# A change to a kernel

A Trainium2 kernel in Tile for eight cores. Each change is traced through the code before it is run; then its result is given, and at the end why.

## The inputs

From the reference program:

~~~python
kernel_name = 'mk_decoder_postln_d1_seqx_r4_97d4a1'
~~~

The reference program's inputs, by name, type and shape, before any split over the cores:

~~~text
x: bfloat16 [32, 128, 1024]
ctx_4096: bfloat16 [32, 128, 1024]
L0_attn_wq: bfloat16 [1024, 1024]
L0_attn_wk: bfloat16 [256, 1024]
L0_attn_wv: bfloat16 [256, 1024]
L0_attn_wo: bfloat16 [1024, 1024]
L0_xattn_weight: bfloat16 [128, 128, 3]
L0_ffn_A: bfloat16 [8, 16, 1024]
L0_ffn_B: bfloat16 [8, 1024, 16]
L0_ffn_Wr: bfloat16 [8, 1024]
L0_ffn_br: bfloat16 [8]
~~~

## The kernel

This version passes the check below.

~~~python
import math
import ml_dtypes
import numpy as np
from concourse import bass, mybir
from concourse.libnrt import PhysicalAddress, logical_to_physical_core_id
from concourse.kernels.custom_comms.operand import get_peer_info
B8 = ("core_a", "core_b", "hbm")
BF = mybir.dt.bfloat16
F32 = mybir.dt.float32
I32 = mybir.dt.int32
ACT = mybir.ActivationFunctionType
ALU = mybir.AluOpType
AX = mybir.AxisListType
ENG = mybir.EngineType
NB = 4
D = 1024
LN_EPS = 1e-5
COS_EPS = 1e-8
SCALE = 1.0 / math.sqrt(32.0)
HUGE = 3e38
SAFE = 1e18
G_BUFS = 14
def input_shard_spec():
    return {"x": (B8, None, None), "ctx_4096": (B8, None, None)}
def phys_of(logical):
    return PhysicalAddress.from_phys(logical_to_physical_core_id(logical))
def host_tables():
    ident = np.eye(128, dtype=np.float32)
    rot = np.zeros((128, 128), np.float32)
    for h in range(4):
        for d in range(16):
            rot[h * 32 + d, h * 32 + d + 16] = -1.0
            rot[h * 32 + d + 16, h * 32 + d] = 1.0
    up = np.arange(128)[None, :] >= np.arange(128)[:, None]
    mask_qk = np.where(up.T, HUGE, -HUGE).astype(np.float32)
    onehot = np.zeros((128, 64), np.float32)
    onehot[:, 31] = 1.0
    ones = np.ones((128, 128), np.float32)
    bf = np.concatenate([ident, rot.T, rot, mask_qk, ones, onehot], axis=1)
    inv = 1.0 / 10000.0 ** (np.arange(0, 32, 2, dtype=np.float32) / 32)
    fr = np.arange(128, dtype=np.float32)[:, None] * inv[None, :]
    emb = np.concatenate([fr, fr], axis=-1).T
    cs = np.concatenate([np.tile(np.cos(emb), (4, 1)), np.tile(np.sin(emb), (4, 1))], axis=1)
    return np.ascontiguousarray(bf.astype(ml_dtypes.bfloat16)), np.ascontiguousarray(cs.astype(np.float32))
def kernel(tc, ins, outs):
    nc = tc.nc
    x, ctx = ins["x"], ins["ctx_4096"]
    wq, wk, wv, wo = (ins["L0_attn_w" + s] for s in "qkvo")
    xw = ins["L0_xattn_weight"]
    fA, fB, fW, fb = (ins["L0_ffn_" + s] for s in ("A", "B", "Wr", "br"))
    out = outs[0]
    nc.scalar.preload_act_table_set("natural_log_exp_and_others")
    bf_np, cs_np = host_tables()
    bf_dram = nc.inline_tensor(bf_np, name="tab_bf")
    cs_dram = nc.inline_tensor(cs_np, name="tab_cs")
    with (
        tc.sbuf_pool(name="keep", bufs=1) as keep,
        tc.sbuf_pool(name="work", bufs=1) as work,
        tc.sbuf_pool(name="tiny", bufs=8) as tiny,
        tc.tile_pool(name="dram", bufs=1, space=bass.MemoryType.DRAM) as dram,
        tc.psum_pool(name="ps", bufs=1) as ps,
    ):
        replay = []
        def small(name):
            return ps.tile([128, 512], F32, tag="ol" if replay else "y", bufs=2 if replay else 4, name=name)
        def smallb(name):
            return ps.tile([128, 8, 128], BF, tag="y", bufs=4, name=name)
        def side(name, dtype=F32):
            return ps.tile([128, 512] if dtype == F32 else [128, 8, 128], dtype, tag="ol", bufs=2, name=name)
        def bank(name):
            return ps.tile([128, 512], F32, tag="sc", bufs=2, name=name)
        gath = [dram.tile([7, 128, D], BF, name=f"gath{b}") for b in range(NB)]
        wr16 = dram.tile([16, D], BF, name="wr16")
        rnd = dram.tile([NB * D + 1], F32, name="rnd")
        simd = dram.tile([2, NB * D + 4], BF, name="simd")
        x_sb = keep.tile([128, NB, D], BF, name="x_sb")
        xT = keep.tile([128, 8, 512], BF, name="xT")
        wkT = keep.tile([128, 8, 256], BF, name="wkT")
        wvT = keep.tile([128, 8, 256], BF, name="wvT")
        wqT = keep.tile([128, 8, 2, 4, 128], BF, name="wqT")
        woT = keep.tile([128, 2, 4, D], BF, name="woT")
        kT = keep.tile([128, 2, 2, 512], BF, name="kT")
        V = keep.tile([128, NB, 256], BF, name="V")
        t1 = keep.tile([128, 2, 4, 512], BF, name="t1")
        t2 = keep.tile([128, 2, 4, 512], BF, name="t2")
        attnT = keep.tile([128, 2, 4, 512], BF, name="attnT")
        S = keep.tile([128, 3, NB, D], BF, name="S")
        AT = keep.tile([128, 8, 144], BF, name="AT")
        Bt = keep.tile([128, 128, 8], BF, name="Bt")
        Wc = keep.tile([128, 3, 128], BF, name="Wc")
        brow = keep.tile([1, 8], BF, name="brow")
        tb = keep.tile([128, 704], BF, name="tb")
        cs = keep.tile([128, 256], F32, name="cs")
        minus_half = keep.tile([128, 1], F32, name="minus_half")
        acc = keep.tile([128, NB, 12], F32, name="acc")
        flags = [keep.tile([1, 1], I32, name=f"flag{g}") for g in range(2)]
        x1 = [keep.tile([128, D], BF, name=f"x1_{b}") for b in range(NB)]
        x2 = [keep.tile([128, D], BF, name=f"x2_{b}") for b in range(NB)]
        ot = [keep.tile([128, D], BF, name=f"ot_{b}") for b in range(NB)]
        loT = [keep.tile([128, 128], BF, name=f"loT_{b}") for b in range(NB)]
        ident, rotT, rot, mask_qk, ones = (tb[:, i * 128:(i + 1) * 128] for i in range(5))
        onehot = tb[:, 640:704]
        cosb = cs[:, 0:128].unsqueeze(1).to_broadcast([128, 4, 128])
        sinb = cs[:, 128:256].unsqueeze(1).to_broadcast([128, 4, 128])
        def v4(ap):
            return ap.rearrange("p (b s) -> p b s", b=4)
        def bsl(b):
            return slice(b * 128, (b + 1) * 128)
        junk = keep.tile([128, 512], BF, name="junk")
        nc.vector.memset(junk[:], 0.0)
        nc.vector.memset(minus_half[:], -0.5)
        nc.sync.dma_start(out=tb[:, 0:128], in_=bf_dram[:, 0:128])
        for b in range(NB):
            nc.sync.dma_start(out=x_sb[:, b, :], in_=x[b, :, :])
        p = ps.tile([128, 512], F32, tag="ol", bufs=2, name="warm")
        for _ in range(9):
            nc.tensor.matmul(p[:], junk[:, 0:128], junk[:], start=True, stop=True)
        for c in range(2):
            nc.sync.dma_start_transpose(wkT[:, :, bsl(c)], wk[bsl(c), :])
        wq_parts = []
        def load_wq(c):
            for r in range(4):
                t = work.tile([128, D], BF, tag="g", bufs=G_BUFS, name="wqn")
                nc.sync.dma_start_transpose(t[:].rearrange("p (i o) -> p i o", i=8), wq[bsl(c * 4 + r), :])
                wq_parts.append(t)
        nc.sync.dma_start(out=cs[:], in_=cs_dram[:, :])
        nc.sync.dma_start(out=tb[:, 128:704], in_=bf_dram[:, 128:704])
        load_wq(0)
        for c in range(2):
            nc.sync.dma_start_transpose(wvT[:, :, bsl(c)], wv[bsl(c), :])
        e = [work.tile([128, D], BF, tag="g", bufs=G_BUFS, name=f"cx{b}") for b in range(NB)]
        for b in range(NB):
            nc.sync.dma_start(out=e[b][:], in_=ctx[b, :, :])
        load_wq(1)
        for t in range(8):
            nc.sync.dma_start_transpose(woT[:, :, :, bsl(t)].rearrange("p c r o -> p (c r) o"), wo[bsl(t), :])
        xwn = work.tile([128, 128, 3], BF, name="xwn")
        nc.sync.dma_start(out=xwn[:], in_=xw[:, :, :])
        nc.sync.dma_start(out=brow[:], in_=fb[:].unsqueeze(0))
        for i in range(2):
            nc.sync.dma_start(out=wr16[i * 8:(i + 1) * 8, :], in_=fW[:, :])
        bn = work.tile([128, 8, 8, 16], BF, name="bn")
        nc.sync.dma_start(out=bn[:].rearrange("p h o r -> p h (o r)"),
                          in_=fB[:, :, :].rearrange("h (p o) r -> p h (o r)", o=8))
        nc.sync.dma_start_transpose(AT[:, :, 0:128], fA[:, :, :].rearrange("h r d -> (h r) d"))
        nc.sync.dma_start_transpose(AT[:, :, 128:144], wr16[:, :])
        for b in range(NB):
            p = smallb("xp")
            for i in range(8):
                nc.tensor.transpose(p[:, i, :], x_sb[:, b, bsl(i)], ident)
            (nc.scalar.copy if b % 2 else nc.vector.tensor_copy)(xT[:, :, bsl(b)], p[:])
        kps = []
        for c in range(2):
            p = small("kp")
            for i in range(8):
                nc.tensor.matmul(p[:], wkT[:, i, bsl(c)], xT[:, i, :], start=(i == 0), stop=(i == 7))
            kc = work.tile([128, 512], BF, tag="kc", bufs=2, name="kc")
            ks = work.tile([128, 512], BF, tag="ks", bufs=2, name="ks")
            nc.vector.tensor_mul(v4(kc[:]), v4(p[:]), cosb)
            nc.vector.tensor_mul(v4(ks[:]), v4(p[:]), sinb)
            kps.append((kc, ks))
        for c in range(2):
            kc, ks = kps[c]
            p1, p2 = small("k1"), small("k2")
            nc.tensor.matmul(p1[:], ident, kc[:], start=True, stop=False)
            nc.tensor.matmul(p1[:], rotT, ks[:], start=False, stop=True)
            nc.scalar.copy(kT[:, 0, c, :], p1[:])
            nc.tensor.matmul(p2[:], rot, kc[:], start=True, stop=False)
            nc.tensor.matmul(p2[:], ident, ks[:], start=False, stop=True)
            nc.scalar.copy(kT[:, 1, c, :], p2[:])
        def v_proj(b):
            p = small("vp")
            for i in range(8):
                nc.tensor.matmul(p[:, 0:256], xT[:, i, bsl(b)], wvT[:, i, :], start=(i == 0), stop=(i == 7))
            nc.scalar.copy(V[:, b, :], p[:, 0:256])
        def keep_warm(n):
            p = ps.tile([128, 512], F32, tag="ol", bufs=2, name="warm")
            for _ in range(n):
                nc.tensor.matmul(p[:], junk[:, 0:128], junk[:], start=True, stop=True)
        def q_proj(c, g):
            p = small("qp")
            for i in range(8):
                nc.tensor.matmul(p[:], wqT[:, i, c, g, :], xT[:, i, :], start=(i == 0), stop=(i == 7))
            nc.vector.tensor_mul(v4(t1[:, c, g, :]), v4(p[:]), cosb)
            nc.vector.tensor_mul(v4(t2[:, c, g, :]), v4(p[:]), sinb)
        def q_perm(c):
            for r in range(4):
                nc.vector.tensor_copy(wqT[:, :, c, :, r * 32:(r + 1) * 32],
                                      wq_parts[c * 4 + r][:].rearrange("p (i g d) -> p i g d", i=8, g=4))
        q_perm(0)
        for g in range(4):
            q_proj(0, g)
        probs = {}
        def att_scores(c, b, h):
            P = work.tile([128, 2, 4, 128], BF, tag="P", bufs=4, name="P")
            for j in range(2):
                r = h * 2 + j
                rs = slice(r * 32, (r + 1) * 32)
                sc = bank("sc")
                for v, t in ((0, t1), (1, t2)):
                    nc.tensor.matmul(v4(sc[:]), kT[rs, v, c, bsl(b)], t[rs, c, :, bsl(b)], start=(v == 0), stop=(v == 1))
                i = c * 4 + r
                nc.scalar.activation(P[:, j].rearrange("p g q -> p (g q)"), sc[:], ACT.Exp, scale=SCALE,
                                     accum_out=acc[:, b, i:i + 1])
                nc.gpsimd.affine_select(out=P[:, j], in_=P[:, j], pattern=[[0, 4], [1, 128]], compare_op=ALU.is_ge,
                                        fill=0.0, base=0, channel_multiplier=-1)
            probs[c, b, h] = P
        def att_values(c, b, h):
            P = probs.pop((c, b, h))
            ol = ps.tile([128, 2, 2, 128], F32, tag="ol", bufs=2, name="ol")
            for u in (1, 0):
                for j in range(2):
                    hv = (c * 4 + h * 2 + j) * 32
                    lhs = ones[:, 0:32] if u else V[:, b, hv:hv + 32]
                    for g in range(4):
                        nc.tensor.matmul(ol[g * 32:(g + 1) * 32, u, j, :], lhs, P[:, j, g, :],
                                         start=True, stop=True)
            lr = work.tile([128, 2, 128], F32, tag="lr", bufs=2, name="lr")
            nc.scalar.activation(lr[:], ol[:, 1], ACT.Ln)
            rr = work.tile([128, 2, 128], F32, tag="rr", bufs=2, name="rr")
            nc.scalar.activation(rr[:], lr[:], ACT.Exp, scale=-1.0, accum_out=acc[:, b, 8 + c * 2 + h:9 + c * 2 + h])
            nc.vector.tensor_mul(attnT[:, c, h * 2:h * 2 + 2, bsl(b)], ol[:, 0], rr[:])
        def attention_true_max(c, b):
            bs = bsl(b)
            ol = bank("olm")
            for r in range(4):
                rs = slice(r * 32, (r + 1) * 32)
                hv = (c * 4 + r) * 32
                s = side("sm")
                for g in range(4):
                    for v, t in ((0, t1), (1, t2)):
                        nc.tensor.matmul(s[:, bsl(g)], t[rs, c, g, bs], kT[rs, v, c, bs], start=(v == 0), stop=(v == 1))
                sm = work.tile([128, 4, 128], F32, tag="sm", name="sm")
                nc.vector.tensor_tensor(sm[:], v4(s[:]), mask_qk.unsqueeze(1).to_broadcast([128, 4, 128]), ALU.min)
                m = tiny.tile([128, 4], F32, tag="m", name="m")
                nc.vector.tensor_reduce(m[:], sm[:], axis=AX.X, op=ALU.max)
                nm = tiny.tile([128, 4], F32, tag="nmx", name="nmx")
                nc.vector.tensor_scalar(nm[:], m[:], -SCALE, None, ALU.mult)
                pm = work.tile([128, 4, 128], BF, tag="P", bufs=4, name="pm")
                z = tiny.tile([128, 4], F32, tag="zx", name="zx")
                for g in range(4):
                    nc.scalar.activation(pm[:, g, :], sm[:, g, :], ACT.Exp, bias=nm[:, g:g + 1], scale=SCALE,
                                         accum_out=z[:, g:g + 1])
                rz = tiny.tile([128, 4], F32, tag="rzx", name="rzx")
                nc.vector.reciprocal(rz[:], z[:])
                nc.vector.tensor_mul(pm[:], pm[:], rz[:].unsqueeze(2).to_broadcast([128, 4, 128]))
                pt = side("pt", BF)
                for g in range(4):
                    nc.tensor.transpose(pt[:, g, :], pm[:, g, :], ident)
                pts = work.tile([128, 512], BF, tag="ks", bufs=2, name="pts")
                nc.vector.tensor_copy(v4(pts[:]), pt[:, 0:4, :])
                for g in range(4):
                    nc.tensor.matmul(ol[g * 32:(g + 1) * 32, bsl(r)], V[:, b, hv:hv + 32], pts[:, bsl(g)],
                                     start=True, stop=True)
            nc.vector.tensor_copy(attnT[:, c, :, bs], v4(ol[:]))
        live = {}
        def stats(key, h):
            d = live[key]
            if "st" not in d:
                d["st"] = tiny.tile([128, 2, 6], F32, tag="st", name="st")
            nc.vector.bn_stats(d["st"][:, h, :], d["y"][h][:])
        def norm_scale(key):
            d = live[key]
            mv = tiny.tile([128, 2], F32, tag="mv", name="mv")
            nc.vector.bn_aggr(mv[:], d["st"][:])
            rs = tiny.tile([128, 1], F32, tag="rs", name="rs")
            lv = tiny.tile([128, 1], F32, tag="lv", name="lv")
            nc.vector.tensor_scalar(lv[:], mv[:, 1:2], LN_EPS, None, ALU.add)
            nc.gpsimd.tensor_tensor(rs[:], lv[:], minus_half[:], ALU.pow)
            d["mv"], d["rs"] = mv, rs
        def norm_apply(key, dst):
            d = live.pop(key)
            mv, rs, y = d["mv"], d["rs"], d["y"]
            nb = tiny.tile([128, 1], F32, tag="nb", name="nb")
            nc.vector.tensor_scalar(nb[:], mv[:, 0:1], rs[:], -1.0, ALU.mult, ALU.mult)
            nc.vector.tensor_scalar(dst[:, 0:512], y[0][:], mv[:, 0:1], rs[:], ALU.subtract, ALU.mult)
            nc.scalar.activation(dst[:, 512:1024], y[1][:], ACT.Identity, bias=nb[:], scale=rs[:])
        def stage_a(b, step):
            key = ("A", b)
            if step in "xy":
                h = "xy".index(step)
                d = live.setdefault(key, {"y": []})
                if h == 1:
                    stats(key, 0)
                if len(d["y"]) == h:
                    d["y"].append(small("y1"))
                y = d["y"][h]
                hs = slice(h * 512, (h + 1) * 512)
                nc.tensor.matmul(y[:], ident, x_sb[:, b, hs], start=True, stop=False)
                for i in range(8):
                    nc.tensor.matmul(y[:], attnT[:, i // 4, i % 4, bsl(b)], woT[:, i // 4, i % 4, hs],
                                     start=False, stop=(i == 7))
            elif step == "m":
                stats(key, 1)
                norm_scale(key)
            else:
                norm_apply(key, x1[b])
        def stage_b(b, step):
            key = ("B", b)
            if step == "x":
                if key not in live:
                    y = [small("y2a"), small("y2b")]
                    g = [work.tile([128, D], BF, tag="g", bufs=G_BUFS, name=f"g{k}") for k in range(3)]
                    live[key] = {"y": y, "g": g}
                y, g = live[key]["y"], live[key]["g"]
                nc.vector.tensor_mul(g[1][:], x1[b][:], S[:, 1, b, :])
                for h in range(2):
                    hs = slice(h * 512, (h + 1) * 512)
                    nc.tensor.matmul(y[h][:], ident, x1[b][:, hs], start=True, stop=False)
                for h in range(2):
                    hs = slice(h * 512, (h + 1) * 512)
                    nc.tensor.matmul(y[h][:], Wc[:, 1, :], g[1][:, hs], start=False, stop=False)
                for k in (0, 2):
                    nc.vector.tensor_mul(g[k][:], x1[b][:], S[:, k, b, :])
            elif step == "y":
                y, g = live[key]["y"], live[key]["g"]
                for h in range(2):
                    a0 = 1 if h == 0 else 0
                    a1 = 512 if h == 0 else 511
                    nc.tensor.matmul(y[h][:, a0:512], Wc[:, 0, :], g[0][:, h * 512 + a0 - 1:h * 512 + 511],
                                     start=False, stop=False)
                    nc.tensor.matmul(y[h][:, 0:a1], Wc[:, 2, :], g[2][:, h * 512 + 1:h * 512 + 1 + a1],
                                     start=False, stop=True)
            elif step == "m":
                stats(key, 0)
                stats(key, 1)
                norm_scale(key)
            else:
                norm_apply(key, x2[b])
        def stage_c(b, step):
            key = ("C", b)
            if step == "x":
                p = side("x2p", BF)
                for i in range(8):
                    nc.tensor.transpose(p[:, i, :], x2[b][:, bsl(i)], ident)
                if key not in live:
                    live[key] = work.tile([128, D], BF, tag="g", bufs=G_BUFS, name="x2T")
                x2T = live[key]
                nc.vector.tensor_copy(x2T[:].rearrange("p (i s) -> p i s", i=8), p[:])
            elif step == "y":
                x2T = live[key]
                f = side("f1")
                for i in range(8):
                    nc.tensor.matmul(f[:, 0:136], x2T[:, bsl(i)], AT[:, i, 0:136], start=(i == 0), stop=False)
                nc.tensor.matmul(f[:, 128:136], ones[0:1, :], brow[:], start=False, stop=True)
                nm = tiny.tile([128, 1], F32, tag="nm", name="nm")
                nc.vector.tensor_reduce(nm[:], f[:, 128:136], axis=AX.X, op=ALU.max, negate=True)
                ex = tiny.tile([128, 8], F32, tag="ex", name="ex")
                z = tiny.tile([128, 1], F32, tag="z", name="z")
                nc.scalar.activation(ex[:], f[:, 128:136], ACT.Exp, bias=nm[:], accum_out=z[:])
                live[key] = f, ex, z
            else:
                f, ex, z = live.pop(key)
                rz = tiny.tile([128, 1], F32, tag="rz", name="rz")
                nc.vector.reciprocal(rz[:], z[:])
                sx = tiny.tile([128, 8], F32, tag="sx", name="sx")
                nc.vector.tensor_scalar(sx[:], ex[:], rz[:], 16.0, ALU.mult, ALU.mult)
                lo_ = work.tile([128, 8, 16], BF, tag="lo", bufs=2, name="lo")
                nc.vector.tensor_mul(lo_[:], f[:, 0:128].rearrange("p (h r) -> p h r", h=8),
                                     sx[:].unsqueeze(2).to_broadcast([128, 8, 16]))
                p = side("lop", BF)
                nc.tensor.transpose(p[:, 0, :], lo_[:].rearrange("p h r -> p (h r)"), ident)
                nc.vector.tensor_copy(loT[b][:], p[:, 0, :])
        def stage_e(b, step):
            key = ("E", b)
            if step == "x":
                if key not in live:
                    live[key] = {"y": [small("y3a"), small("y3b")] if b == NB - 1 else [bank("y3a"), bank("y3b")]}
                y = live[key]["y"]
                for h in range(2):
                    hs = slice(h * 512, (h + 1) * 512)
                    nc.tensor.matmul(y[h][:], ident, x2[b][:, hs], start=True, stop=False)
                for h in range(2):
                    hs = slice(h * 512, (h + 1) * 512)
                    nc.tensor.matmul(y[h][:], loT[b][:], Bt[:].rearrange("p a b -> p (a b)")[:, hs],
                                     start=False, stop=True)
            elif step == "m":
                stats(key, 0)
                stats(key, 1)
                norm_scale(key)
            else:
                norm_apply(key, ot[b])
        def guard(group):
            n = NB // 2
            lm = tiny.tile([128, 1], F32, tag="lm", name="lm")
            nc.vector.tensor_reduce(lm[:], acc[:, group * n:(group + 1) * n, :], axis=AX.XY, op=ALU.max)
            bad = tiny.tile([128, 1], BF, tag="bad", name="bad")
            nc.vector.tensor_scalar(bad[:], lm[:], SAFE, None, ALU.is_gt)
            pf = ps.tile([128, 512], F32, tag="ol", bufs=2, name="pf")
            nc.tensor.matmul(pf[0:1, 0:1], ones[:, 0:1], bad[:], start=True, stop=True)
            nc.vector.tensor_copy(flags[group][:], pf[0:1, 0:1])
        prods = []
        def products(b):
            e2 = work.tile([128, D], BF, tag="g", bufs=G_BUFS, name="e2")
            ed = work.tile([128, D], BF, tag="g", bufs=G_BUFS, name="ed")
            prods.append((e2, ed))
            nc.scalar.activation(e2[:], e[b][:], ACT.Square)
            nc.vector.memset(ed[:, 0:1], 0.0)
            nc.vector.tensor_mul(ed[:, 1:D], e[b][:, 1:D], e[b][:, 0:D - 1])
        sims = {}
        def column_sums():
            pss = sims["pss"] = small("pss")
            for j in range(2):
                for q in range(8):
                    for b in range(NB):
                        nc.tensor.matmul(pss[b * 32:(b + 1) * 32, j * 128:(j + 1) * 128], onehot[:, 31 - q:63 - q],
                                         prods[b][j][:, bsl(q)], start=(q == 0 and j == 0), stop=(q == 7),
                                         skip_group_check=True)
        def similarities():
            pss = sims["pss"]
            ss = work.tile([128, 256], F32, name="ss")
            nc.vector.tensor_copy(ss[:], pss[:, 0:256])
            lg = work.tile([128, 128], F32, name="lg")
            nc.vector.tensor_scalar(lg[:], ss[:, 0:128], COS_EPS * COS_EPS, None, ALU.max)
            nc.scalar.activation(lg[:], lg[:], ACT.Ln)
            rn = work.tile([128, 128], F32, name="rn")
            nc.scalar.activation(rn[:], lg[:], ACT.Exp, scale=-0.5)
            rns = work.tile([128, 128], F32, name="rns")
            nc.gpsimd.memset(rns[:], 0.0)
            zz = work.tile([1, 2], F32, name="zz")
            nc.gpsimd.memset(zz[:], 0.0)
            zb = work.tile([1, 8], BF, name="zb")
            nc.gpsimd.memset(zb[:], 0.0)
            nc.sync.dma_start(out=rnd[0:1].unsqueeze(0), in_=zz[:, 0:1])
            nc.sync.dma_start(out=simd[:, 0:1].rearrange("j o -> o j"), in_=zb[:, 0:2])
            nc.sync.dma_start(out=simd[:, NB * D + 1:NB * D + 4].unsqueeze(0),
                              in_=zb[:, 0:6].rearrange("o (j f) -> o j f", j=2))
            def flat(t, off, b):
                return t[off + b * D:off + (b + 1) * D].rearrange("(q t) -> q t", t=128)
            for b in range(NB):
                nc.sync.dma_start(out=flat(rnd, 1, b), in_=rn[b * 32:b * 32 + 8, :])
            for b in range(NB):
                nc.sync.dma_start(out=rns[b * 32:b * 32 + 8, :], in_=flat(rnd, 0, b))
            sim = work.tile([128, 2, 128], BF, name="sim")
            tmp = work.tile([128, 2, 128], F32, name="tmp")
            nc.gpsimd.tensor_mul(tmp[:, 1, :], ss[:, 0:128], rn[:])
            nc.gpsimd.tensor_mul(sim[:, 1, :], tmp[:, 1, :], rn[:])
            nc.gpsimd.tensor_mul(tmp[:, 0, :], ss[:, 128:256], rn[:])
            nc.gpsimd.tensor_mul(sim[:, 0, :], tmp[:, 0, :], rns[:])
            for b in range(NB):
                nc.sync.dma_start(out=simd[:, 1 + b * D:1 + (b + 1) * D].rearrange("j (q t) -> q j t", t=128),
                                  in_=sim[b * 32:b * 32 + 8])
            for k in (1, 0, 2):
                lo = 0
                for j in range(3):
                    hi = next((c for c in range(128) if (3 * c + k) // 128 > j), 128)
                    off = 2 - k + (1 if j == 2 else 0)
                    src = simd[j % 2, off:off + NB * D]
                    nc.sync.dma_start(out=S[lo:hi, k, :, :].rearrange("p b f -> p (b f)"),
                                      in_=src.partition_broadcast(hi - lo))
                    lo = hi
        def small_weights():
            bn2 = work.tile([128, 8, 8, 16], BF, name="bn2")
            nc.vector.tensor_copy(bn2[:], bn[:].rearrange("p h o r -> p o h r"))
            p = smallb("bp")
            for i in range(8):
                nc.tensor.transpose(p[:, i, :], bn2[:, i].rearrange("p h r -> p (h r)"), ident)
            nc.scalar.copy(Bt[:].rearrange("p a b -> p b a"), p[:])
            p = smallb("xwp")
            for k in range(3):
                nc.tensor.transpose(p[:, k, :], xwn[:, :, k], ident)
            nc.scalar.copy(Wc[:], p[:, 0:3, :])
        done = []
        def run(text):
            for t in text.split():
                done.append(t)
                kind, n = t[0], int(t[1])
                if kind in "SP":
                    (att_scores if kind == "S" else att_values)(n, int(t[2]), "ab".index(t[3]))
                elif kind in "ABCE":
                    {"A": stage_a, "B": stage_b, "C": stage_c, "E": stage_e}[kind](n, t[2])
                elif kind == "Q":
                    q_proj(1, n)
                elif kind == "Y":
                    column_sums()
                elif kind == "G":
                    guard(n)
                elif kind == "T":
                    similarities()
                elif kind == "W":
                    small_weights()
                elif kind == "V":
                    v_proj(n)
                elif kind == "H":
                    tc.mark_branch_hint_location(f"row_max{n}", "LikelyTaken")
                elif kind == "J":
                    keep_warm(n)
        q_perm(1)
        for b in range(NB):
            products(b)
        with tc.collective(replica_groups=[list(range(8))], shared_outs=[t[:] for t in gath], sems=4) as cc:
            def finish(b):
                for arm in tc.SwitchCoreId(engines=[ENG.Pool, ENG.SP], n=128):
                    r = arm.logical % 8
                    if r == 0:
                        if b == 0:
                            cc.wait_entry_barrier(synchronizes=[t[:] for t in gath])
                        ov = out[:, :, :].rearrange("(r b) p f -> b r p f", b=NB)
                        nc.sync.dma_start(out=ov[b, 0], in_=ot[b][:])
                        inc = 0
                        for q in range(1, 8):
                            peer = get_peer_info(phys_of(arm.logical + q), arm.pa)
                            inc += peer.peer_dma_mask.bit_count()
                        cc.wait_inc(cc.sems[b], inc, acquire=[gath[b][:]])
                        nc.sync.dma_start(out=ov[b, 1:8], in_=gath[b][:])
                    else:
                        peer = get_peer_info(arm.pa, phys_of(arm.logical - r))
                        cc.remote_dma(gath[b][r - 1], ot[b][:], remote_sem=cc.sems[b],
                                      pid=peer.peer_pid, routing_id=peer.peer_routing_id,
                                      dma_engine_mask=peer.peer_dma_mask)
            def check_sums(group):
                fv = nc.values_load(flags[group][0:1, 0:1], min_val=0, max_val=128)
                with tc.If(fv > 0, preferred_fallthrough_block=True, label=f"row_max{group}"):
                    batches = range(group * NB // 2, (group + 1) * NB // 2)
                    for b in batches:
                        for c in range(2):
                            attention_true_max(c, b)
                    replay.append(True)
                    run(" ".join(sorted((t for t in done if t[0] in "ABCE" and int(t[1]) in batches), key=lambda t: (t[1], t[0]))))
                    replay.pop()
            with tc.manual_schedule(engines={ENG.PE, ENG.Activation}):
                run("S00a V0 V1 S00b V2 V3 P00a S01a Q0 P00b S01b Q1 P01a Y0 T0 S02a Q2 P01b Q3 P02a S10a W0 H0 S10b J2 P10a S02b J2 P10b "
                    "S11a A0x P02b S11b A0y P11a S12a A0m P11b S12b A1x A0n P12a S03a A1y P12b B0x S03b A1m "
                    "P03a B0y S13a A2x A1n B0m P03b S13b A2y B0n P13a B1x A2m C0x P13b B1y A2n A3x B1m C0y A3y B1n "
                    "A3m C0z G0 B2x A3n E0x B2y E0m E0n")
                check_sums(0)
                run("H1")
                finish(0)
                run("C1x B2m C1y G1 B3x C1z B2n B3y E1x C2x B3m E1m C2y E1n B3n")
                finish(1)
                run("C2z")
                check_sums(1)
                run("C3x E2x C3y E2m C3z E2n")
                finish(2)
                run("E3x E3m E3n")
                finish(3)
~~~

## The check

Each version is built for the chip and then run in the instruction-level simulator with its race detector on. The run must end, and the outputs must be finite and agree with the reference within bounds. A version can fail by a data race, a semaphore race, a deadlock, NaN or inf, wrong values, a read of memory that it has not written, or a refusal by the build. The simulator fills memory that was never written with NaN and refuses most reads of bytes that still belong to an earlier tile. Tile gives a tile its slot at its first write; tiles of one tag take their slots in the order in which the code first writes them, while other ready work may be reordered; a deadlock over slots is found when the kernel is built.

## Change 1, to the kernel above

~~~diff
--- before.py
+++ after.py
@@ -20,6 +20,8 @@
 HUGE = 3e38
 SAFE = 1e18
 G_BUFS = 14
+HALVES = ((0, 0, 512), (1, 0, 512))
+QUARTERS = ((0, 0, 256), (0, 256, 256), (1, 0, 256), (1, 256, 256))
 def input_shard_spec():
     return {"x": (B8, None, None), "ctx_4096": (B8, None, None)}
 def phys_of(logical):
@@ -69,7 +71,8 @@
             return ps.tile([128, 512] if dtype == F32 else [128, 8, 128], dtype, tag="ol", bufs=2, name=name)
         def bank(name):
             return ps.tile([128, 512], F32, tag="sc", bufs=2, name=name)
-        gath = [dram.tile([7, 128, D], BF, name=f"gath{b}") for b in range(NB)]
+        gath = [dram.tile([7, 128, D], BF, name=f"gath{b}") for b in range(NB - 1)]
+        tails = [dram.tile([7, 128, D // 2], BF, name=f"tail{h}") for h in range(2)]
         wr16 = dram.tile([16, D], BF, name="wr16")
         rnd = dram.tile([NB * D + 1], F32, name="rnd")
         simd = dram.tile([2, NB * D + 4], BF, name="simd")
@@ -93,7 +96,7 @@
         cs = keep.tile([128, 256], F32, name="cs")
         minus_half = keep.tile([128, 1], F32, name="minus_half")
         acc = keep.tile([128, NB, 12], F32, name="acc")
-        flags = [keep.tile([1, 1], I32, name=f"flag{g}") for g in range(2)]
+        flag = keep.tile([1, 1], I32, name="flag")
         x1 = [keep.tile([128, D], BF, name=f"x1_{b}") for b in range(NB)]
         x2 = [keep.tile([128, D], BF, name=f"x2_{b}") for b in range(NB)]
         ot = [keep.tile([128, D], BF, name=f"ot_{b}") for b in range(NB)]
@@ -268,13 +271,17 @@
             nc.vector.tensor_scalar(lv[:], mv[:, 1:2], LN_EPS, None, ALU.add)
             nc.gpsimd.tensor_tensor(rs[:], lv[:], minus_half[:], ALU.pow)
             d["mv"], d["rs"] = mv, rs
-        def norm_apply(key, dst):
+        def norm_apply(key, dst, cuts=HALVES):
             d = live.pop(key)
             mv, rs, y = d["mv"], d["rs"], d["y"]
             nb = tiny.tile([128, 1], F32, tag="nb", name="nb")
             nc.vector.tensor_scalar(nb[:], mv[:, 0:1], rs[:], -1.0, ALU.mult, ALU.mult)
-            nc.vector.tensor_scalar(dst[:, 0:512], y[0][:], mv[:, 0:1], rs[:], ALU.subtract, ALU.mult)
-            nc.scalar.activation(dst[:, 512:1024], y[1][:], ACT.Identity, bias=nb[:], scale=rs[:])
+            for k, (h, c0, n) in enumerate(cuts):
+                src, to = y[h][:, c0:c0 + n], dst[:, h * 512 + c0:h * 512 + c0 + n]
+                if k % 2 == 0:
+                    nc.vector.tensor_scalar(to, src, mv[:, 0:1], rs[:], ALU.subtract, ALU.mult)
+                else:
+                    nc.scalar.activation(to, src, ACT.Identity, bias=nb[:], scale=rs[:])
         def stage_a(b, step):
             key = ("A", b)
             if step in "xy":
@@ -379,16 +386,15 @@
                 stats(key, 1)
                 norm_scale(key)
             else:
-                norm_apply(key, ot[b])
-        def guard(group):
-            n = NB // 2
+                norm_apply(key, ot[b], cuts=QUARTERS if b == NB - 1 else HALVES)
+        def guard():
             lm = tiny.tile([128, 1], F32, tag="lm", name="lm")
-            nc.vector.tensor_reduce(lm[:], acc[:, group * n:(group + 1) * n, :], axis=AX.XY, op=ALU.max)
+            nc.vector.tensor_reduce(lm[:], acc[:], axis=AX.XY, op=ALU.max)
             bad = tiny.tile([128, 1], BF, tag="bad", name="bad")
             nc.vector.tensor_scalar(bad[:], lm[:], SAFE, None, ALU.is_gt)
             pf = ps.tile([128, 512], F32, tag="ol", bufs=2, name="pf")
             nc.tensor.matmul(pf[0:1, 0:1], ones[:, 0:1], bad[:], start=True, stop=True)
-            nc.vector.tensor_copy(flags[group][:], pf[0:1, 0:1])
+            nc.vector.tensor_copy(flag[:], pf[0:1, 0:1])
         prods = []
         def products(b):
             e2 = work.tile([128, D], BF, tag="g", bufs=G_BUFS, name="e2")
@@ -474,7 +480,7 @@
                 elif kind == "Y":
                     column_sums()
                 elif kind == "G":
-                    guard(n)
+                    guard()
                 elif kind == "T":
                     similarities()
                 elif kind == "W":
@@ -482,55 +488,56 @@
                 elif kind == "V":
                     v_proj(n)
                 elif kind == "H":
-                    tc.mark_branch_hint_location(f"row_max{n}", "LikelyTaken")
+                    tc.mark_branch_hint_location("row_max", "LikelyTaken")
                 elif kind == "J":
                     keep_warm(n)
         q_perm(1)
         for b in range(NB):
             products(b)
-        with tc.collective(replica_groups=[list(range(8))], shared_outs=[t[:] for t in gath], sems=4) as cc:
+        with tc.collective(replica_groups=[list(range(8))], shared_outs=[t[:] for t in gath + tails], sems=5) as cc:
             def finish(b):
+                parts = [(b, 0, gath[b])] if b < NB - 1 else [(b, 0, tails[0]), (b + 1, 512, tails[1])]
                 for arm in tc.SwitchCoreId(engines=[ENG.Pool, ENG.SP], n=128):
                     r = arm.logical % 8
                     if r == 0:
                         if b == 0:
-                            cc.wait_entry_barrier(synchronizes=[t[:] for t in gath])
+                            cc.wait_entry_barrier(synchronizes=[t[:] for t in gath + tails])
                         ov = out[:, :, :].rearrange("(r b) p f -> b r p f", b=NB)
-                        nc.sync.dma_start(out=ov[b, 0], in_=ot[b][:])
+                        for _, lo, g in parts:
+                            hi = lo + D // len(parts)
+                            nc.sync.dma_start(out=ov[b, 0, :, lo:hi], in_=ot[b][:, lo:hi])
                         inc = 0
                         for q in range(1, 8):
                             peer = get_peer_info(phys_of(arm.logical + q), arm.pa)
                             inc += peer.peer_dma_mask.bit_count()
-                        cc.wait_inc(cc.sems[b], inc, acquire=[gath[b][:]])
-                        nc.sync.dma_start(out=ov[b, 1:8], in_=gath[b][:])
+                        for k, lo, g in parts:
+                            cc.wait_inc(cc.sems[k], inc, acquire=[g[:]])
+                            nc.sync.dma_start(out=ov[b, 1:8, :, lo:lo + D // len(parts)], in_=g[:])
                     else:
                         peer = get_peer_info(arm.pa, phys_of(arm.logical - r))
-                        cc.remote_dma(gath[b][r - 1], ot[b][:], remote_sem=cc.sems[b],
-                                      pid=peer.peer_pid, routing_id=peer.peer_routing_id,
-                                      dma_engine_mask=peer.peer_dma_mask)
-            def check_sums(group):
-                fv = nc.values_load(flags[group][0:1, 0:1], min_val=0, max_val=128)
-                with tc.If(fv > 0, preferred_fallthrough_block=True, label=f"row_max{group}"):
-                    batches = range(group * NB // 2, (group + 1) * NB // 2)
-                    for b in batches:
+                        for k, lo, g in parts:
+                            cc.remote_dma(g[r - 1], ot[b][:, lo:lo + D // len(parts)], remote_sem=cc.sems[k],
+                                          pid=peer.peer_pid, routing_id=peer.peer_routing_id,
+                                          dma_engine_mask=peer.peer_dma_mask)
+            def check_sums():
+                fv = nc.values_load(flag[0:1, 0:1], min_val=0, max_val=128)
+                with tc.If(fv > 0, preferred_fallthrough_block=True, label="row_max"):
+                    for b in range(NB):
                         for c in range(2):
                             attention_true_max(c, b)
                     replay.append(True)
-                    run(" ".join(sorted((t for t in done if t[0] in "ABCE" and int(t[1]) in batches), key=lambda t: (t[1], t[0]))))
+                    run(" ".join(sorted((t for t in done if t[0] in "ABCE"), key=lambda t: (t[1], t[0]))))
                     replay.pop()
             with tc.manual_schedule(engines={ENG.PE, ENG.Activation}):
                 run("S00a V0 V1 S00b V2 V3 P00a S01a Q0 P00b S01b Q1 P01a Y0 T0 S02a Q2 P01b Q3 P02a S10a W0 H0 S10b J2 P10a S02b J2 P10b "
                     "S11a A0x P02b S11b A0y P11a S12a A0m P11b S12b A1x A0n P12a S03a A1y P12b B0x S03b A1m "
-                    "P03a B0y S13a A2x A1n B0m P03b S13b A2y B0n P13a B1x A2m C0x P13b B1y A2n A3x B1m C0y A3y B1n "
-                    "A3m C0z G0 B2x A3n E0x B2y E0m E0n")
-                check_sums(0)
-                run("H1")
+                    "P03a S13a A2x A1n B0y P03b S13b B0m A2y B0n P13a B1x A2m C0x P13b B1y A2n G0 A3x B1m C0y A3y B1n C0z A3m")
+                check_sums()
+                run("B2x E0x A3n B2y E0m C1x B2m E0n")
                 finish(0)
-                run("C1x B2m C1y G1 B3x C1z B2n B3y E1x C2x B3m E1m C2y E1n B3n")
+                run("C1y J2 B3x C1z B2n J2 B3y E1x J2 C2x E1m B3m J2 C2y E1n")
                 finish(1)
-                run("C2z")
-                check_sums(1)
-                run("C3x E2x C3y E2m C3z E2n")
+                run("B3n J3 C2z C3x J2 E2x C3y E2m J3 C3z E2n")
                 finish(2)
                 run("E3x E3m E3n")
                 finish(3)
~~~

### Trace

1. Hunks in order.
 - `HALVES` and `QUARTERS` are new tuples of (half, start, width).
 - `gath` shrinks to three [7,128,1024] DRAM tiles, and `tails` adds two of [7,128,512].
 - `flags` becomes one `flag`.
 - `norm_apply` loops over `cuts`; `stage_e` passes `QUARTERS` for batch 3.
 - `guard()` reduces all of `acc`.
 - The "G" and "H" branches lose their group.
 - The collective has 5 semaphores, and `finish` iterates over `parts`.
 - `check_sums()` covers four batches and replays every A/B/C/E token in `done`.
 - The schedule strings move B0y, G0, the single check, A3n, B2x, E0, and add J tokens.

2. `norm_apply` with `HALVES`: k=0 is vector on `y[0][:, 0:512]` into 0:512, and k=1 is activation on `y[1]` into 512:1024. This matches the removed lines. With `QUARTERS`: k=0 vector h0 0:256, k=1 scalar h0 256:512, k=2 vector h1 into 512:768, k=3 scalar h1 into 768:1024. All 1024 columns are written once.

3. Do quarters 0 and 1 collide in a PSUM bank? Both read `y[0]`, one 2 KiB bank, from VectorE and ScalarE. The Trainium skill's PSUM page says even read against read raises a collision in the same bank and quadrant. Tile serializes any same-bank pair of two engines within a tensor, and here both accesses are on one tile. That costs time only.

4. `finish`. For b=0..2, `parts` has one entry (b, 0, `gath[b]`) with width 1024, as before. For b=3 it is (3, 0, `tails[0]`) and (4, 512, `tails[1]`), width 512. Semaphores 0..4 number five, matching `sems=5`. Each sender issues one `remote_dma` per part on `cc.sems[k]`, destination `g[r - 1]` of [128,512] and source `ot[3][:, lo:lo+512]` of [128,512]. The receiver sums the masks of seven peers into `inc` and waits that value on each `sems[k]`. No two streams share a semaphore. `acquire=[g[:]]` names the tile read next. The output slices 0:512 and 512:1024 cover the row, and both tails are in `shared_outs` and in the entry barrier.

5. `guard()`. Columns 0..7 of `acc` come from `att_scores`, and 8..11 from `att_values`. Are all 48 written before G0? The last values token is P13b, before "B1y A2n G0"; S00a through S13b and every P token precede it. Closed by that order. `flag` is written by the copy from `pf` and read by `values_load`. The hint label "row_max" equals the If label.

6. PSUM tag "y", four slots. At A2x, A1 holds two and B0 two; A2x waits on A1n's vector half reading `y[0]`. A1n's inputs come from A1m, already traced, and its ScalarE half follows the S13a exps, whose matmuls precede A2x on PE. B0y after A2x does not feed A1n, so no cycle forms. B1x takes the slots B0n frees, A3x and A3y those of A2n. At the check B1n has released two and A3 holds two. B2x takes two, A3n frees two, B3x takes those. E3x uses slots freed by B2n and B3n. No cycle.

7. Tag "ol", two slots, and "sc". In "C1y J2 B3x C1z", `f1` holds one, the warm tile the other and releases without a reader; `lop` follows the multiply reading `f`. "C3y E2m J3 C3z" has the same shape. E0x, E1x and E2x use `bank`; E0n precedes E1x and E1n precedes E2x. Closed.

8. The replay: which stages stand half done at `check_sums()`? Tokens run so far: A0, A1, A2 in full; B0, B1 in full; C0 in full; A3x, A3y, A3m. No A3n. So `live` holds ("A",3) with `y` of two tiles, `st`, `mv`, `rs`. In the earlier version both checks came where every started stage of their batches was finished, so nothing in `live` crossed an If.

9. Replay by hand. First trip A0x, A0y, A0m, A0n: `setdefault` makes a fresh entry and A0n pops it, so nothing survives. Middle trip B1 likewise. Last trip A3x: `d` is the existing entry, `len(d["y"]) == h` is 2 == 0, false, so `y[0]` is rewritten in place. A3y: `"st" not in d` is false, so the outer `st` is rewritten. Then A3m calls `norm_scale`, which has no such test: `mv = tiny.tile(...)`, `rs = tiny.tile(...)`, then `d["mv"], d["rs"] = mv, rs`. The Python entry now points at tiles whose only writers, `bn_aggr` and the gpsimd `pow`, sit inside the `tc.If`.

10. Does anything after the If restore the old tiles? The next run string starts "B2x E0x A3n". A3n calls `norm_apply(("A",3), x1[3])`, which pops the entry and reads `mv[:, 0:1]` and `rs[:]`. Python tracing always executes the If body, so the instructions emitted for A3n name the inner tiles on both paths. The original A3m tiles lose their reader.

11. Which path runs? `flag` is above zero only where a row sum exceeds `SAFE` = 1e18. With ordinary drawn inputs it is 0 and the body is skipped, so `mv` and `rs` read by A3n are never written at run time.

12. What lies in those slots? With eight bufs and in-turn slots: outer A0, A1, B0, A2, B1, A3 are tiles 1 to 6; replay A0, B0, A1, B1, A2, A3 are 7 to 12. Tile 12 would fall in slot 4, which outer A2's statistics last wrote. `rs` counts the same. The exact slot choice is not printed; any slot holds either another tile's bytes or nothing. The simulator refuses most reads of bytes that still belong to an earlier tile. If neither guard fired, `x1[3]` would be normalised by another batch's mean and scale.

13. Other replay effects: A3's outer `st` keeps its slot while five further `st` tiles pass, and the taken path would be right. B2, C1 and E0 had not begun, so no other entry crosses the If.

14. Weighing. The collective split, quarter cuts and PSUM rotation close. The fault expected is A3n reading `mv` and `rs` of tiles written only in the skipped If, on every schedule with ordinary inputs. It is likely met first as a refused read of another tile's data; wrong or mildly wrong values in batch 3 come second, if the ownership check does not see a skipped branch.

Verdict before the run: it reads memory that it has not written, or goes out of bounds (chance of passing: 10 in 100).

### Result

The version read memory that it had not written, or went out of bounds.

~~~text
concourse.bass_interp.WorkerFailure: Worker process crashed during simulation: 1 (exit code 1), 2 (exit code 1), 3 (exit code 1), 4 (exit code 1), 5 (exit code 1), 6 (exit code 1), 7 (exit code 1), 8 (exit code 1)
Worker 1 raised RuntimeError: Attempt to read data for sbuf tensor mv_2712 (id: 433) accessed memory that's potentially conflicting with
- mv_1229 (line 267, id: 147)
(The other workers' errors are in this exception's `
~~~

## Trying a fix

Steps 9 and 10 found it: `mv_2712`, id 433, is likely the tile of the replayed A3m that A3n reads; its slot still belongs to `mv_1229`, id 147, made at line 267. The repair tried here is to keep `mv` and `rs` across the If, as `st` is kept.

~~~diff
--- before.py
+++ after.py
@@ -265,11 +265,12 @@
         def norm_scale(key):
             d = live[key]
-            mv = tiny.tile([128, 2], F32, tag="mv", name="mv")
+            if "mv" not in d:
+                d["mv"] = tiny.tile([128, 2], F32, tag="mv", name="mv")
+                d["rs"] = tiny.tile([128, 1], F32, tag="rs", name="rs")
+            mv, rs = d["mv"], d["rs"]
             nc.vector.bn_aggr(mv[:], d["st"][:])
-            rs = tiny.tile([128, 1], F32, tag="rs", name="rs")
             lv = tiny.tile([128, 1], F32, tag="lv", name="lv")
             nc.vector.tensor_scalar(lv[:], mv[:, 1:2], LN_EPS, None, ALU.add)
             nc.gpsimd.tensor_tensor(rs[:], lv[:], minus_half[:], ALU.pow)
-            d["mv"], d["rs"] = mv, rs
         def norm_apply(key, dst, cuts=HALVES):
             d = live.pop(key)
~~~

A3n now reads the tiles that the outer A3m wrote, and a taken If rewrites those same tiles. Finished stages still pop their entries and get fresh tiles. One `mv` and one `rs` stay live across the replay, whose five other norms take the remaining seven slots in turn, so no slot deadlock is expected. No other entry in `live` crosses the If. The main remaining risk is a fault in the split transfer of batch 3 that the crash hid. Chance of passing: 88 in 100.

The patched version passed the check.

The pass confirms that the patch cures the fault: A3n reads tiles that an executed A3m wrote. It does not show that the If body ran with the flag set, and the patched version was not run on a chip. The patch takes back no part of the change. `stage_c` has the same replacement in `live[key] = f, ex, z`, harmless here because C0z has popped its entry before the check.

## Why change 1 failed

A tile read after the If must be written on both paths; the rule follows from the code and the refused read. Before the change neither check found a half-done stage in the batches that it replayed. A chip would likely be harmed too (not run): by the code A3n would normalise `x1[3]` with whatever bytes its two slots held.

The trace in hindsight. The forecast made before the first run was right, by the right cause. Steps 9 and 10 decided it. The order of twelve `mv` tiles in step 12 recounts correctly; its slot choice was a stated guess, and the message does not confirm it.

Step 8 is false in "so nothing in `live` crossed an If": ("B",2) did cross the first one, after B2x and B2y and before B2m. The batch filter kept it out of the replay. Step 4 is false in "waits that value on each `sems[k]`": `cc.wait_inc` only declares the gain, and the later read of `g` waits, through `acquire=`.

Step 11 is too narrow in "only where a row sum exceeds `SAFE`": columns 8 to 11 of `acc` hold sums of the reciprocals `rr`, so a very small softmax denominator can raise `flag` too.

The result settles step 14's doubt: the ownership check does see the skipped branch. The patched version's pass bears out its view that the collective split, the quarter cuts and the PSUM rotation close.

To carry over. When a runtime check moves so that a multi-step stage stands half done across it, list every entry in the builder's dictionary at that point and check that the conditional replay replaces no stored tile that code after the check reads. Where the replay recomputes such a tile, rewriting it in place, as the patch does, keeps it written on both paths; an entry whose tiles and inputs the replay leaves alone does not meet this fault.
